# A change to a kernel

A Trainium2 kernel in raw Bass. Each change is traced through the code before it is run; then its result is given, and at the end why.

## The inputs

From the reference program:

~~~python
kernel_name = 'mk_gps_d2_gnn_r16_f355c3'
~~~

The reference program's inputs, by name, type and shape:

~~~text
x: float32 [625, 768]
src: int32 [10000]
dst: int32 [10000]
edge_type_3: int32 [10000]
node_type_3: int32 [625]
L0_gnn_node_emb: float32 [3, 128]
L0_gnn_w_rel1: float32 [3, 896, 896]
L0_gnn_w_root1: float32 [896, 896]
L0_gnn_b1: float32 [896]
L0_gnn_w_rel2: float32 [3, 896, 768]
L0_gnn_w_root2: float32 [896, 768]
L0_gnn_b2: float32 [768]
L0_gnn_w_rel3: float32 [3, 768, 768]
L0_gnn_w_root3: float32 [768, 768]
L0_gnn_b3: float32 [768]
L0_mix_W_qkv: float32 [768, 2304]
L0_mix_b_qkv: float32 [2304]
L0_mix_W_proj: float32 [768, 768]
L0_mix_b_proj: float32 [768]
L0_mix_random_features: float32 [256, 64]
L0_ffn_w_fc: float32 [192, 768]
L0_ffn_b_fc: float32 [192]
L0_ffn_w_proj: float32 [768, 192]
L0_ffn_b_proj: float32 [768]
L0_ffn_alpha_e: float32 [3]
L0_ffn_alpha_r: float32 [3]
L1_gnn_W: float32 [768, 768]
L1_gnn_b: float32 [768]
L1_mix_W_qkv: float32 [768, 2304]
L1_mix_W_proj: float32 [768, 768]
L1_mix_b_proj: float32 [768]
L1_mix_gamma: float32 [768]
L1_mix_beta: float32 [768]
L1_mix_random_features: float32 [256, 64]
L1_ffn_Wg_s: float32 [1, 768, 1536]
L1_ffn_Wu_s: float32 [1, 768, 1536]
L1_ffn_Wd_s: float32 [1, 1536, 768]
L1_ffn_Wg_r: float32 [8, 768, 1536]
L1_ffn_Wu_r: float32 [8, 768, 1536]
L1_ffn_Wd_r: float32 [8, 1536, 768]
L1_ffn_W_router: float32 [768, 8]
L1_ffn_expert_bias: float32 [8]
~~~

## The kernel

This version passes the check below. Parts that the changes do not touch are left out, as marked.

~~~python
from contextlib import ExitStack
import numpy as np
import concourse.bass as bass
from concourse import mybir
F32 = mybir.dt.float32
F32R = mybir.dt.float32r
BF16 = mybir.dt.bfloat16
F16 = mybir.dt.float16
I32 = mybir.dt.int32
U32 = mybir.dt.uint32
ALU = mybir.AluOpType
ACT = mybir.ActivationFunctionType
AX = mybir.AxisListType
P = 128
NODES = 625
TT = (NODES + P - 1) // P
TS = [min(P, NODES - P * t) for t in range(TT)]
ROWS = [(t, 0, P) for t in range(TT - 1)] + [(TT - 1, 0, 112), (TT - 1, 112, TS[TT - 1])]
HN = 314
NT = 2 * HN
D = 768
KD = D // P
# ... lines 23 to 29 left out
HEADS = 12
PAIRS = HEADS // 2
DH = 64
VW = 2 * DH + 2
MF = 256
# ... lines 35 to 39 left out
WE_MIX, WE_GNN, WE_MOE = KD * 256, K1 * 256, KD * 384
RING_SLOTS = 2
# ... lines 42 to 54 left out
class Stream:
    def __init__(self, ring, chunks):
        self.ring, self.chunks, self.base = ring, chunks, len(ring.parts)
        ring.parts += [len(parts) for _, _, parts in chunks]
# ... lines 59 to 62 left out
    def views(self, n):
        kt, cols, _ = self.chunks[n]
        slot = (self.base + n) % RING_SLOTS
        return [b[:, slot, 0:kt * cols].rearrange("p (k c) -> p k c", c=cols) for b in (self.ring.hi, self.ring.lo)]
def load_chunk(sp, st, n):
    g, ring = st.base + n, st.ring
    kt, cols, parts = st.chunks[n]
    if g >= RING_SLOTS:
        sp.wait_ge(ring.lo_done, g - RING_SLOTS + 1)
    dst = ring.raw[:, g % RING_SLOTS, 0:kt * cols].rearrange("p (k c) -> p k c", c=cols)
    for c0, c1, src in parts:
        sp.dma_start(dst[:, :, c0:c1], src).then_inc(ring.loaded[g % RING_SLOTS], 16)
# ... lines 75 to 77 left out
def stream_loads(sp, st, first=RING_SLOTS):
    for n in range(first, len(st.chunks)):
# ... lines 80 to 82 left out
def ring_high(act, st, n):
    if n == len(st.chunks):
        act.wait_ge(*st.freed[n - RING_SLOTS])
        return ring_high(act, st.next, 0)
    if n >= RING_SLOTS:
        act.wait_ge(*st.freed[n - RING_SLOTS])
    g, ring = st.base + n, st.ring
    size = st.chunks[n][0] * st.chunks[n][1]
    act.wait_ge(ring.loaded[g % RING_SLOTS], ring.landed(g))
    act.activation(ring.hi[:, g % RING_SLOTS, 0:size], ring.raw[:, g % RING_SLOTS, 0:size], ACT.Copy).then_inc(ring.hi_done, 1)
def ring_low(dve, st, n):
    if n == len(st.chunks):
        return ring_low(dve, st.next, 0)
    g, ring = st.base + n, st.ring
    size = st.chunks[n][0] * st.chunks[n][1]
    raw, hi, lo = [b[:, g % RING_SLOTS, 0:size] for b in (ring.raw, ring.hi, ring.lo)]
    dve.wait_ge(ring.hi_done, g + 1)
    dve.tensor_tensor(lo, raw, hi.bitcast(F32), ALU.subtract).then_inc(ring.lo_done, 1)
# ... lines 101 to 105 left out
def attend_chunks(w_qkv):
    pw = weight_view(w_qkv)
    chunks = {}
    for c, n in enumerate(V_CHUNK):
        chunks[n] = (KD, 256, [(0, 256, pw[:, :, 2 * D + c * 256:2 * D + (c + 1) * 256])])
    for p, n in enumerate(PAIR_CHUNK):
        chunks[n] = (KD, 256, [(0, P, pw[:, :, p * P:(p + 1) * P]), (P, 2 * P, pw[:, :, D + p * P:D + (p + 1) * P])])
    return [chunks[n] for n in range(len(chunks))]
# ... lines 114 to 117 left out
def rgcn_chunks(w_rel, w_root):
    d_in, d_out = w_root.shape
    sides, chunks = (w_rel[0], w_rel[1], w_rel[2], w_root), []
    for c, w in column_cuts(d_out):
        for group in (sides[0:2], sides[2:4]) if w == P else [(m,) for m in sides]:
            chunks.append((d_in // P, w * len(group),
                           [(w * i, w * (i + 1), weight_view(m)[:, :, c:c + w]) for i, m in enumerate(group)]))
    return chunks
def split_product(pe, out, lhs, rhs, first, last):
    for i, (a, b) in enumerate(((0, 0), (0, 1), (1, 0))):
        mm = pe.matmul(out, lhs[a], rhs[b], start=(first and i == 0), stop=(last and i == 2))
    return mm
def split_product_wide(pe, bank_pair, lhs, rhs, first, last):
    for i, (a, b) in enumerate(((0, 0), (0, 1), (1, 0))):
# ... lines 132 to 166 left out
    link(dve.tensor_tensor(k.rstd[:], k.rstd[:], k.tmp5[:], ALU.mult))
VALUE_LEADS = (0, 1, 2, 7, 3)
LEAD_CHUNKS = 4
def phase_attend(k, name, second, rf=None):
    FUNC = ACT.Exp if second else ACT.Relu
    KV_SCALE = 1.0 / MF if second else 1.0 / (DH * MF)
# ... lines 173 to 179 stand in the diff
        rfin = early[:, 1024:1024 + 2 * DH].rearrange("p (a d) -> p a d", a=2) if second else k.features_in
        qk = k.sb(f"{name}_qk", [P, 2, 2, NT], F32R)
        phik = k.sb(f"{name}_phik", [P, TT, 2, 512], F32R)
        phiq = k.sb(f"{name}_phiq", [P, 4, 2, NT], F32R)
        at_f = feature_major(k.a)
        kv = k.sb(f"{name}_kv", [P, 2, 4, P], F32R)
# ... lines 186 to 191 stand in the diff
            sqf = scratch[:, 2 * NT:4 * NT].rearrange("p (a n) -> p a n", a=2)
            den = scratch[:, 4 * NT:5 * NT]
            sq = k.sb(f"{name}_sq", [P, 2, 2, NT], F32R)
            nh = k.sb(f"{name}_nh", [P, 512], F32R)
            tiny = k.sb(f"{name}_tiny", [P, 1], F32)
            k.x_dram = k.nc.dram_tensor("x_dram", (NODES, D), F32).ap()
        else:
            bv, bq, bp = k.v_bias, k.qk_bias, k.out_bias
# ... lines 200 to 206 stand in the diff
        block = ctx.enter_context(k.nc.Block())
        KEYS, QUERIES = 1, 0
        qk_pair = {KEYS: k.pair[1], QUERIES: k.pair[2]}
        def qk_count(p, a):
            return 2 * p + (1 if a == KEYS else 2)
        def key_bank(t):
            return k.banks[6 + t % 2][0:TS[t], 0:512]
# ... lines 214 to 219 stand in the diff
        def own(hd):
            return slice(hd * DH, (hd + 1) * DH)
        def other(hd):
            return slice((1 - hd) * DH, (2 - hd) * DH)
        def num_pair(hd):
            return k.pair[0] if hd == 0 else k.pair[3 if second else 1]
# ... lines 226 to 232 left out
        def _(pool):
            k.clear_last(pool)
            def square_low(p):
                for a in (KEYS, QUERIES):
                    pool.wait_ge(s["sq_hi"], qk_count(p, a))
                    if p >= 1:
                        if a == KEYS:
                            pool.wait_ge(s["pk_mm"], TT * p)
                        else:
                            pool.wait_ge(s["pq_mm"], 4 * p)
# ... lines 243 to 248 left out
        def _(pe):
            def values(c):
                pe.wait_ge(*st.split(V_CHUNK[c]))
                wh = st.views(V_CHUNK[c])
                for t in range(TT):
                    i = c * TT + t
                    if second and i < TT - 1:
                        continue
# ... lines 257 to 267 left out
            def project_unit(p, u):
                if p == PAIRS:
                    return
                a, j = (KEYS, QUERIES)[u // KD], u % KD
                n = PAIR_CHUNK[p]
                if u == 0:
                    pe.wait_ge(*st.split(n))
                    if p >= 2 and second:
                        pe.wait_ge(s["kv_f"], p - 1)
                    elif p >= 2:
                        pe.wait_ge(s["num_f"], 2 * (p - 2) + 1)
                mm = split_product_wide(pe, qk_pair[a], [w[:, j, a * P:(a + 1) * P] for w in st.views(n)],
                                        lambda b, h: k.xt[:, j, b, h * HN:(h + 1) * HN], j == 0, j == KD - 1)
                if j == KD - 1:
                    mm.then_inc(s["qk_mm"], 1)
            def features_k(p):
                pe.wait_ge(s["qk_lo"], qk_count(p, KEYS))
                for t in range(TT):
# ... lines 286 to 288 left out
                    if t < 2 and p >= 1:
                        pe.wait_ge(s["pq_hi"] if second else s["pq_lo"], 4 * p)
                        if second:
                            pe.wait_ge(s["den_f"], 2 * p - 1)
                            pe.wait_ge(s["num_f"], 2 * p - 1)
# ... lines 294 to 298 left out
                    for hd in range(2):
                        out = key_bank(t)[:, hd * MF:(hd + 1) * MF]
# ... lines 301 to 304 left out
                    project_unit(p + 1, t)
                project_unit(p + 1, TT)
            def features_q(p):
                for m in range(4):
                    i = p * 4 + m
                    if m == 0:
# ... lines 311 to 313 left out
                        elif second:
                            pe.wait_ge(s["den_f"], 2 * p)
                            pe.wait_ge(s["num_f"], 2 * p)
                        else:
                            pe.wait_ge(s["num_f"], 2 * p)
                    if m == 1:
                        pe.wait_ge(s["pk_hi"] if second else s["pk_lo"], TT * (p + 1))
                    if m >= 2:
                        pe.wait_ge(s["pq_hi"] if second else s["pq_lo"], i - 1)
                    pair = query_pair(m)
                    hd, e = divmod(m, 2)
                    for a in range(2):
                        for h in range(2):
                            mm = pe.matmul(pair[:, h, 0:HN], rf2[:, a, e * P:(e + 1) * P],
                                           qk[:, QUERIES, hd, h * HN:(h + 1) * HN],
                                           start=(a == 0), stop=(a == 1 and not second))
                    if second:
                        if m == 0:
                            pe.wait_ge(s["sq_lo"], qk_count(p, QUERIES))
                        for a in range(2):
                            for h in range(2):
                                mm = pe.matmul(pair[:, h, 0:HN], nh[:, m * P:(m + 1) * P],
                                               sq[:, QUERIES, a, h * HN:(h + 1) * HN], start=False, stop=(a == 1))
                    mm.then_inc(s["pq_mm"], 1)
                    if second and m < 3:
                        project_unit(p + 1, KD + m)
# ... lines 340 to 351 stand in the diff
                        for a in range(2):
                            mm = pe.matmul(kv_bank(hd)[:, e, :], phik[0:TS[t], t, a, m * P:(m + 1) * P],
                                           vt[0:TS[t], t, 2 * p + hd, :], start=(t == 0 and a == 0),
# ... lines 355 to 363 stand in the diff
                                                    lambda b, h: phiq[:, m, b, h * HN:(h + 1) * HN],
                                                    m == 2 * hd, m == 2 * hd + 1)
                            continue
                        for b in range(2):
                            for h in range(2):
                                mm = pe.matmul(num_pair(hd)[:, h, 0:HN], kv[:, 0, m, :], phiq[:, m, b, h * HN:(h + 1) * HN],
                                               start=(m == 2 * hd and b == 0), stop=(m == 2 * hd + 1 and b == 1))
                    mm.then_inc(s["at_mm"], 1)
# ... lines 372 to 377 left out
            for a in range(2):
                mm = pe.transpose(k.banks[7][0:DH, a * P:(a + 1) * P], rfin[:, a, :], k.ident[:])
            mm.then_inc(s["rf_turned"], 1)
            for u in range(2 * KD):
                project_unit(0, u)
            values(2)
            pe.wait_ge(s["rf_ready"], 1)
            for p in range(PAIRS):
# ... lines 386 to 393 stand in the diff
            if second:
                act.dma_start(rfin, rf.rearrange("(a p) d -> p a d", p=P)).then_inc(s["rf_in"], 16)
            def v_high(i):
                c, t = divmod(i, TT)
                dst = vt[0:TS[t], t, 4 * c:4 * c + 4, 0:DH]
# ... lines 399 to 404 left out
                act.activation(dst, src.rearrange("p (h d) -> p h d", d=DH), ACT.Copy).then_inc(s["v_hi"], 1)
            def qk_high(p, a, heads=(0, 1)):
                act.wait_ge(s["qk_mm"], qk_count(p, a))
                if p >= 1:
                    if a == KEYS:
                        act.wait_ge(s["pk_mm"], TT * p)
                    else:
                        act.wait_ge(s["pq_mm"], 4 * p)
                for hd in heads:
                    src, dst = qk_pair[a][own(hd), :, 0:HN], halves(qk[own(hd), a, hd, :])
                    if second:
                        ins = act.activation(dst, src, ACT.Copy)
                    else:
                        ins = act.activation(dst, src, ACT.Identity, bias=bq[own(hd), a * PAIRS + p:a * PAIRS + p + 1])
# ... lines 419 to 428 left out
            if not second:
                ring_high(act, st, 1)
            for i in range(2 * TT):
                v_high(i)
                if i % TT == TT - 1:
                    ring_high(act, st, 2 + i // TT)
# ... lines 435 to 438 left out
            if second:
# ... lines 440 to 443 left out
                ring_high(act, st, 4)
            else:
                ring_high(act, st, 4)
                v_high(2 * TT)
                v_high(2 * TT + 1)
            for i in range(2 * TT + 2, 3 * TT):
                v_high(i)
            for p in range(PAIRS):
                for t in range(TT):
# ... lines 453 to 459 stand in the diff
                        elif p >= 1:
                            act.wait_ge(s["pq_lo"], 4 * p)
                        act.activation(pf[0:TS[t], t % 2, 0:512], key_bank(t), FUNC).then_inc(s["pk_f"], 1)
                    act.activation(phik[0:TS[t], t, 0, :], key_bank(t), FUNC).then_inc(s["pk_hi"], 1)
                    if not second and p >= 1 and t in (1, 2):
# ... lines 465 to 467 left out
                for m in range(4):
                    i = p * 4 + m
                    src = query_pair(m)[:, :, 0:HN]
                    act.wait_ge(s["pq_mm"], i + 1)
                    if p >= 1 and m == 0:
                        act.wait_ge(s["at_mm"], 2 * p)
                    if second:
                        if m >= 2:
                            act.wait_ge(s["pq_lo"], i - 1)
                        else:
                            act.wait_ge(s["pk_lo"], TT * (p + 1))
                        act.activation(halves(pf[:, m % 2, :]), src, FUNC).then_inc(s["pq_f"], 1)
                    act.activation(halves(phiq[:, m, 0, :]), src, FUNC).then_inc(s["pq_hi"], 1)
                    if m == 0 and p + 1 < PAIRS and not second:
# ... lines 482 to 503 stand in the diff
                    if p >= 1:
                        act.wait_ge(s["at_out"], p)
                    for n, hd in enumerate((1, 0)):
                        act.wait_ge(s["at_mm"], 2 * p + n + 1)
                        act.activation(halves(den[own(hd), :]), num_pair(hd)[other(hd), :, 0:HN], ACT.Identity,
                                       bias=tiny[other(hd), 0:1]).then_inc(s["den_f"], 1)
                    if p + 1 < PAIRS:
                        squares(p + 1, QUERIES)
                else:
                    for n, hd in enumerate((1, 0)):
                        act.wait_ge(s["at_mm"], 2 * p + n + 1)
                        act.activation(halves(at_f[own(hd), p, :]), num_pair(hd)[other(hd), :, 0:HN], ACT.Copy)\
                            .then_inc(s["at_out"], 1)
# ... lines 517 to 536 stand in the diff
                dve.tensor_tensor(dst, src.rearrange("p (h d) -> p h d", d=DH), hi, ALU.subtract).then_inc(s["v_lo"], 1)
            def values(c):
                for i in range(c * TT, (c + 1) * TT):
                    t = i - c * TT
                    if not second:
                        dve.wait_ge(s["v_mm"], i + 1)
# ... lines 543 to 552 left out
            def qk_low(p, a, heads=(0, 1)):
                for hd in heads:
                    dve.wait_ge(s["qk_hi"], 2 * qk_count(p, a) - 1 + hd)
                    src, hi = qk_pair[a][own(hd), :, 0:HN], halves(qk[own(hd), a, hd, :].bitcast(F32))
                    lo = halves(qk[other(hd), a, hd, :])
                    if second:
                        ins = dve.tensor_tensor(lo, src, hi, ALU.subtract)
                    else:
                        ins = dve.scalar_tensor_tensor(lo, src, bq[own(hd), a * PAIRS + p:a * PAIRS + p + 1], hi,
# ... lines 562 to 564 left out
            def normalise(p):
                dve.wait_ge(s["num_f"], 2 * p + 2)
                dve.tensor_tensor(at_f[:, p, :], at_f[:, p, :], den, ALU.mult).then_inc(s["at_out"], 1)
            if not second:
                ring_low(dve, st, 1)
            values(0)
            ring_low(dve, st, 2)
            values(1)
            ring_low(dve, st, 3)
            dve.wait_ge(s["rf_turned"], 1)
            for hd in range(2):
                ins = dve.tensor_copy(rff[own(hd), :], k.banks[7][0:DH, 0:MF])
# ... lines 577 to 582 left out
            if second:
                v_low(2 * TT)
                v_low(2 * TT + 1)
                ring_low(dve, st, 4)
                for i in range(2 * TT + 2, 3 * TT):
                    v_low(i)
            else:
                ring_low(dve, st, 4)
                values(2)
            for p in range(PAIRS):
                for t in range(TT):
                    dve.wait_ge(s["pk_hi"], p * TT + t + 1)
                    hi = phik[0:TS[t], t, 0, :].bitcast(F32)
                    if second:
                        ins = dve.tensor_tensor(phik[0:TS[t], t, 1, :], pf[0:TS[t], t % 2, 0:512], hi, ALU.subtract)
                    else:
                        ins = dve.scalar_tensor_tensor(phik[0:TS[t], t, 1, :], key_bank(t), 0.0, hi, ALU.max, ALU.subtract)
                    ins.then_inc(s["pk_lo"], 1)
                    if second and p >= 1 and t < 4:
                        quarter = den[:, t * (NT // 4):(t + 1) * (NT // 4)]
                        if t == 0:
                            dve.wait_ge(s["den_f"], 2 * p)
# ... lines 605 to 613 left out
                for m in range(4):
                    dve.wait_ge(s["pq_hi"], p * 4 + m + 1)
                    hi = phiq[:, m, 0, :].bitcast(F32)
                    if second:
                        ins = dve.tensor_tensor(phiq[:, m, 1, :], pf[:, m % 2, :], hi, ALU.subtract)
                    else:
                        ins = dve.scalar_tensor_tensor(halves(phiq[:, m, 1, :]), query_pair(m)[:, :, 0:HN], 0.0, halves(hi),
                                                       ALU.max, ALU.subtract)
# ... lines 622 to 652 stand in the diff
                    at_part = halves(at_f[own(hd), p, :])
                    dve.wait_ge(s["at_out"], 2 * p + n + 1)
                    dve.tensor_tensor(at_part, num_pair(hd)[own(hd), :, 0:HN], at_part, ALU.add).then_inc(s["num_f"], 1)
                if second:
                    for n, hd in enumerate((1, 0)):
                        dve.wait_ge(s["at_mm"], 2 * p + n + 1)
                        dve.tensor_copy(halves(at_f[own(hd), p, :]), num_pair(hd)[own(hd), :, 0:HN]).then_inc(s["num_f"], 1)
# ... lines 660 to 667 left out
def phase_project(k, name, src, dst, edge_type, node_emb, node_type):
    flat = k.psum[:].rearrange("p b n -> p (b n)")
    with ExitStack() as ctx:
        k.begin(ctx)
        st = k.streams[name]
# ... lines 673 to 685 left out
        own = k.sb("own_type", [P, 1], F32)
        spare = k.a[:].rearrange("p t d -> p (t d)")
        cuts = np.cumsum([0, RELS * ET, 2 * (STEPS + 1), ET, STEPS + 1, STEPS, SW, NT, NT]).tolist()
        part = [slice(a, b) for a, b in zip(cuts, cuts[1:])]
# ... lines 690 to 711 left out
        def _(sp):
# ... lines 713 to 724 left out
            for i, e in enumerate((src, dst, edge_type)):
# ... lines 726 to 731 left out
        def _(pool):
            k.clear_last(pool)
            pool.iota(own[:], [[0, 1]], base=0, channel_multiplier=1,
# ... lines 735 to 738 left out
        def _(pe):
            def check():
                pe.wait_ge(s["ones_r"], 1)
                pe.wait_ge(s["decoded"], TT)
                for r in range(RELS):
                    for u in range(TT):
                        for h in range(2):
                            pe.matmul(k.pair[0][:, h, 0:HN], k.ones[:], k.C[:, r, u, h * HN:(h + 1) * HN],
# ... lines 747 to 773 left out
            for c in range(3):
                pe.wait_ge(*st.split(c))
                wh = st.views(c)
                for t in range(TT):
                    i = c * TT + t
                    if i < PROJ_BANKS:
                        continue
# ... lines 781 to 795 left out
            for t in range(TT):
                for h in range(2):
                    mm = pe.matmul(k.pair[2][:, h, 0:HN], k.ones[:], k.C[:, 0, t, h * HN:(h + 1) * HN],
                                   start=(t == 0), stop=(t == TT - 1))
        @block.scalar
        def _(act):
            for t in range(KD):
                act.activation(at[:, t, 0, :], at_f[:, t, :], ACT.Copy).then_inc(s["t_hi"], 1)
            ring_high(act, st, 1)
# ... lines 805 to 808 left out
            for t in range(TT):
# ... lines 810 to 812 left out
                act.activation(quot[:, t % 2, :], raw[:, t % 2, :], ACT.Identity, bias=shift[:, 0:1],
                               scale=1.0 / BASE).then_inc(s["quot"], 1)
# ... lines 815 to 817 left out
                act.activation(quot2[:, t % 2, :], upper[:, t % 2, :], ACT.Identity, bias=shift[:, 0:1],
                               scale=1.0 / BASE).then_inc(s["quot2"], 1)
                if t == 2:
                    ring_high(act, st, 2)
# ... lines 822 to 825 left out
            ring_high(act, st, 3)
        @block.vector
        def _(dve):
# ... lines 829 to 857 left out
            def type_rows():
                dve.wait_ge(s["own_made"], 1)
                for g in range(1, 4):
                    rows = slice(32 * g, 32 * (g + 1))
                    ins = dve.tensor_scalar(own[rows, :], own[rows, :], -32.0 * g, None, ALU.add)
# ... lines 863 to 865 left out
                dve.tensor_scalar(k.kind_rows[:, 0:NODES], type_f, own[:, 0:1], None, ALU.is_equal)
# ... lines 867 to 884 left out
            def steps_to_take():
# ... lines 886 to 888 left out
                link(dve.tensor_reduce(b, k.pair[0][:, :, 0:HN], AX.XY, ALU.add))
# ... lines 890 to 900 left out
            def count_again():
                steps_to_take()
                dve.memset(checks[:, 1:2], 0.0).then_inc(s["added"], TT + 1)
                hot_rows(slice(0, 1))
# ... lines 905 to 924 left out
            ring_low(dve, st, 1)
            for step in range(EARLY):
                decode(step)
            for i in range(3 * TT):
# ... lines 929 to 938 left out
                if i in (TT, 2 * TT):
                    ring_low(dve, st, 1 + i // TT)
# ... lines 941 to 948 left out
BASE = 256
# ... lines 950 to 986 left out
def phase_start(k, src, dst, edge_type, b_qkv, b_proj, rf):
    flat = k.psum[:].rearrange("p b n -> p (b n)")
    with ExitStack() as ctx:
# ... lines 990 to 1015 left out
        def _(sp):
            for i, e in enumerate((src, dst, edge_type)):
# ... lines 1018 to 1031 left out
        def _(pool):
# ... lines 1033 to 1039 left out
            pool.memset(k.ident[:], 0.0).then_inc(s["consts"], 1)
            pool.wait_ge(s["consts"], 1)
            pool.affine_select(out=k.ident[:], in_=k.ident[:], compare_op=ALU.not_equal, fill=1.0, base=0,
                               pattern=[[-1, P]], channel_multiplier=1).then_inc(s["consts"], 1)
        @block.vector
        def _(dve):
# ... lines 1046 to 1051 left out
            def strips(g):
                at = slice(g * GROUP, (g + 1) * GROUP)
# ... lines 1054 to 1056 left out
            def low(i):
                t, j0, j1 = X_TURNS[i]
                dve.wait_ge(s["hi_done"], i + 1)
                at = slice(t * P, t * P + TS[t])
# ... lines 1061 to 1095 left out
            ring_low(dve, k.streams["m0"], 0)
# ... lines 1097 to 1107 left out
        def _(act):
            def hot(n):
# ... lines 1110 to 1114 left out
                act.activation(src_hot[:, n % UNROLL, :], away[:, i % 2, :], ACT.Relu, bias=weight[:, 0, n:n + 1],
                               scale=minus[:, 1, n:n + 1]).then_inc(s["act_hot"], 1)
# ... lines 1117 to 1125 left out
            ring_high(act, k.streams["m0"], 0)
# ... lines 1127 to 1139 left out
        def _(pe):
            def turn(i):
# ... lines 1142 to 1147 left out
                for j in range(j0, j1):
                    mm = pe.transpose(k.banks[7][:, (j - j0) * P:(j - j0) * P + TS[t]], xn[0:TS[t], t, j * P:(j + 1) * P],
                                      k.ident[0:TS[t], 0:TS[t]])
# ... lines 1151 to 1156 left out
            for i in range(3):
                mm = pe.transpose(edges_t[:, i, :], edges_r[:, i, :], k.ident[0:ET, 0:ET])
# ... lines 1159 to 1177 left out
def rgcn_plan(d_out):
    cuts, jobs, chunk_of, y_of, y_jobs = column_cuts(d_out), [], {}, {}, []
    chunks = 0
    for c, (_, w) in enumerate(cuts):
        groups = [(0, 1), (2, 3)] if w == P else [(0,), (1,), (2,), (3,)]
        for group in groups:
            for i, r in enumerate(group):
                chunk_of[c, r] = (chunks, i * w)
            rels = [r for r in group if r < RELS]
            if rels:
                for i, r in enumerate(rels):
                    y_of[c, r] = (len(y_jobs), i * w)
                y_jobs.append((c, rels))
            chunks += 1
# ... lines 1192 to 1203 left out
def phase_rgcn(k, name, h_in, h_out, d_in, d_out, bias, layer, led=0):
# ... lines 1205 to 1208 left out
    with ExitStack() as ctx:
        k.begin(ctx)
        st = k.streams[name]
# ... lines 1212 to 1235 left out
        for job in jobs:
            n = chunk_of[job[1], job[2]][0]
            if job[0] != "G" and n not in seen:
                seen.add(n)
                if layer == 0 and n + 1 < len(st.chunks):
                    begins[job] = n + 1
        ends = {chunk_of[c, r][0]: (kind, c, r) for kind, c, r in jobs if kind != "G"}
        splits = {job: n + RING_SLOTS for n, job in ends.items() if n + RING_SLOTS <= len(st.chunks)}
# ... lines 1244 to 1265 left out
        def _(pe):
            def sum_counts(r):
                if r == 2:
                    pe.wait_ge(s["sum_read"], 2)
                for t in range(TT):
                    for h in range(2):
                        mm = pe.matmul(k.pair[2 + r % 2][:, h, 0:HN], k.ones[:], k.C[:, r, t, h * HN:(h + 1) * HN],
                                       start=(t == 0), stop=(t == TT - 1))
                mm.then_inc(s["sum_mm"], 1)
            def embed_products(n):
                w = st.chunks[n][1]
# ... lines 1277 to 1279 left out
                for a, v in enumerate(st.views(n)):
# ... lines 1281 to 1285 left out
            for job in jobs:
                kind, c, r = job
                n, off = chunk_of[c, r]
                if kind == "Y":
# ... lines 1290 to 1309 left out
                    continue
                for m in range(cuts[c][1] // P):
                    i = g_at[c, r] + m
                    pair = k.pair[2 + i % 2]
# ... lines 1314 to 1317 left out
                    if kind == "G":
                        v, col = y_of[c, r]
                        pe.wait_ge(s["y_lo"], TT * (v + 1))
                        for t in range(TT):
                            for a in range(2):
                                for h in range(2):
                                    mm = pe.matmul(pair[:, h, 0:HN], y[0:TS[t], v % 2, t, a, col + m * P:col + (m + 1) * P],
                                                   k.C[0:TS[t], r, t, h * HN:(h + 1) * HN],
                                                   start=(t == 0 and a == 0), stop=(t == TT - 1 and a == 1))
                    else:
                        pe.wait_ge(*st.split(n))
                        cols = slice(off + m * P, off + (m + 1) * P)
                        wh = [v[:, :, cols] for v in st.views(n)]
                        for j in range(full):
                            mm = split_product_wide(pe, pair, [v[:, j, :] for v in wh],
                                                    lambda b_, h: h_in(j)[:, b_, h * HN:(h + 1) * HN], j == 0, j == kt - 1)
                        if layer == 0:
                            pe.wait_ge(s["ew_lo"], n + 1)
                            for h in range(2):
                                mm = pe.matmul(pair[:, h, 0:HN], ew[0:TYPE_ROWS, n % 2, cols],
# ... lines 1338 to 1345 left out
        def _(act):
            def embed_high(n):
                w = st.chunks[n][1]
# ... lines 1349 to 1382 left out
        def _(dve):
# ... lines 1384 to 1404 left out
            for job in jobs:
# ... lines 1406 to 1422 left out
                ms = cuts[c][1] // P
# ... lines 1424 to 1456 left out
        mm = pe.transpose(banks[j // 4][:, (j % 4) * P:(j % 4) * P + TS[t]], src[0:TS[t], j * P:(j + 1) * P],
                          k.ident[0:TS[t], 0:TS[t]])
    return mm
def turned_high(act, k, t, banks):
    for bank, (j0, j1) in zip(banks, ((0, 4), (4, KD))):
        src = bank[:, 0:(j1 - j0) * P].rearrange("p (j n) -> p j n", n=P)[:, :, 0:TS[t]]
        ins = act.activation(k.xt[:, j0:j1, 0, t * P:t * P + TS[t]], src, ACT.Copy)
    return ins
def turned_low(dve, k, t, banks):
    for bank, (j0, j1) in zip(banks, ((0, 4), (4, KD))):
        src = bank[:, 0:(j1 - j0) * P].rearrange("p (j n) -> p j n", n=P)[:, :, 0:TS[t]]
        at = slice(t * P, t * P + TS[t])
        ins = dve.tensor_tensor(k.xt[:, j0:j1, 1, at], src, k.xt[:, j0:j1, 0, at].bitcast(F32), ALU.subtract)
# ... lines 1470 to 1491 left out
def phase_last_layer_ffn(k, name, h_in, bias, w_fc, b_fc, w_proj, b_proj, alpha_e, alpha_r, led):
# ... lines 1493 to 1496 left out
    with ExitStack() as ctx:
        k.begin(ctx)
        st = k.streams[name]
# ... lines 1500 to 1525 left out
        bp = early[:, 0, :]
# ... lines 1527 to 1573 left out
        def _(sp):
# ... lines 1575 to 1581 left out
            sp.dma_start(bp[HP:HP + 1, :], b_proj.rearrange("(o d) -> o d", o=1)).then_inc(s["ffn_in"], 16)
# ... lines 1583 to 1736 left out
        def _(act):
# ... lines 1738 to 1748 left out
            def normal(n):
                t0, t1 = PARTS[n]
                act.wait_ge(s["shift_made"], n + 1)
                for t in range(t0, t1):
# ... lines 1753 to 1755 left out
                    act.activation(xn(t)[0:ts, :], k.x[0:ts, t, :], ACT.Identity, bias=k.shift[0:ts, t:t + 1],
                                   scale=k.rstd[0:ts, t:t + 1]).then_inc(s["xn_ready"], 1)
# ... lines 1758 to 1766 left out
            def tanh(u):
                c0, c1, g = UNITS_H[u]
                act.wait_ge(s["g_in"], u + 1)
                act.activation(th[u], sq[u], ACT.Tanh, scale=GELU_C).then_inc(s["g_tanh"], 1)
# ... lines 1771 to 1778 left out
            def normal2(n):
                t0, t1 = PARTS[n]
                act.wait_ge(s["shift2_made"], n + 1)
                for t in range(t0, t1):
                    ts = TS[t]
                    act.activation(k.a[0:ts, t, :], k.x[0:ts, t, :], ACT.Identity, bias=k.shift[0:ts, t:t + 1],
                                   scale=k.rstd[0:ts, t:t + 1]).then_inc(s["xn2_ready"], 1)
# ... lines 1786 to 1792 left out
            for n, (kind, c, r) in enumerate(body):
# ... lines 1794 to 1807 left out
                if n == PREP_AT + PREPS:
                    act.activation(w1[HP:HP + 1, 0, 0, :], bp[HP:HP + 1, :], ACT.Copy).then_inc(s["row_hi"], 1)
# ... lines 1810 to 1829 left out
            act.wait_ge(*st.freed[len(st.chunks) - 1])
# ... lines 1831 to 1841 left out
        def _(dve):
# ... lines 1843 to 1912 left out
            def scale(n):
# ... lines 1914 to 2041 left out
        second = lambda j: hb[:, j, :, :]
# ... lines 2043 to 2047 left out
def phase_mix_out(k, name, b_proj, gamma, beta, x_src, bias, router, shared):
    UNITS = 3 * TT
    BANKS = 6
    with ExitStack() as ctx:
        k.begin(ctx)
        st = k.streams[name]
# ... lines 2054 to 2061 left out
        bp, gm, bt, bg = [rows[:, i, :] for i in range(4)]
# ... lines 2063 to 2146 left out
        def _(act):
# ... lines 2148 to 2155 left out
            def normal(n):
                t0, t1 = PARTS[n]
                act.wait_ge(s["shift3_made"], n + 1)
                for t in range(t0, t1):
                    ts = TS[t]
                    act.activation(y_sb[0:ts, t, :], k.x[0:ts, t, :], ACT.Identity, bias=k.shift[0:ts, t:t + 1],
                                   scale=k.rstd[0:ts, t:t + 1]).then_inc(s["xn3_ready"], 1)
# ... lines 2163 to 2165 left out
            def again(t):
# ... lines 2167 to 2169 left out
                act.activation(y_sb[0:TS[t], t, :], k.x[0:TS[t], t, :], ACT.Identity, bias=shift[0:TS[t], t:t + 1],
                               scale=k.rstd[0:TS[t], t:t + 1]).then_inc(s["xn_made"], 1)
# ... lines 2172 to 2176 left out
            for i in range(UNITS):
                c, t = divmod(i, TT)
                act.wait_ge(s["u_mm"], i + 1)
                act.activation(y[0:TS[t], t, 0, c * 256:(c + 1) * 256], unit_bank(i)[0:TS[t], 0:256], ACT.Copy,
                               scale=dinv[0:TS[t], t:t + 1]).then_inc(s["y_hi"], 1)
# ... lines 2182 to 2204 left out
        def _(dve):
# ... lines 2206 to 2246 left out
            def scale(n):
# ... lines 2248 to 2321 left out
GC = 384
# ... lines 2323 to 2334 left out
def load_shared(sp, k, src, i):
    dst = shared_raw(k, i).rearrange("p (k c) -> p k c", c=GC)
    sp.dma_start(dst, src[i]).then_inc(k.moe_loaded[i % RAW], 16)
# ... lines 2338 to 2372 left out
        before = k.sb(f"{name}_before", [P, 2, EXPERTS + 1], F32)
# ... lines 2374 to 2765 left out
CH_ELEMS = KD // 2 * CH_COLS
# ... lines 2767 to 2773 left out
RAWS = 6
# ... lines 2775 to 2789 left out
def load_preset(sp, k, weights, i):
    src = routed_chunk(weights, i)
    at = i % RAWS
    dst = k.moe_raw[:, at * CH_ELEMS:(at + 1) * CH_ELEMS].rearrange("p (k c) -> p k c", k=src.shape[1])
    sp.dma_start(dst, src).then_inc(k.moe_loaded[LOADED_BY[at]], 16)
# ... lines 2795 to 2797 left out
def phase_routed_experts(k, name, routed, shared):
    with ExitStack() as ctx:
# ... lines 2800 to 2854 left out
        def _(sp):
            def load(weights, i):
                src = routed_chunk(weights, i)
                dst = raw[i % RAWS].rearrange("p (k c) -> p k c", k=src.shape[1])
                sp.dma_start(dst, src).then_inc(loaded[i % RAWS], 16)
# ... lines 2860 to 2879 left out
            for i, r in enumerate((1, 2, 4)):
                wait_low(sp, last, NC - RAWS + r)
                take_wait(sp)
                dst = k.moe_raw[:, i * WE_MOE:(i + 1) * WE_MOE].rearrange("p (k c) -> p k c", c=GC)
                sp.dma_start(dst, src[i]).then_inc(k.last_loaded[i], 16)
# ... lines 2885 to 2930 left out
        def _(act):
# ... lines 2932 to 2948 left out
            def job_out(j):
                act.wait_ge(s["now_made"], j + 2)
                act.wait_ge(s["y_mm"], j + 1)
                act.activation(y[:, 0:DC], y_bank(0)[:, 0:DC], ACT.Copy, scale=w_now[:, 0:1]).then_inc(s["y_act"], 1)
                wait_used(act, j, NC - 1)
                act.activation(y[:, DC:D], y_bank(1)[:, 0:DC], ACT.Copy, scale=w_now[:, 0:1]).then_inc(s["y_act"], 1)
# ... lines 2955 to 3293 left out
        after, between = RING * CH_ELEMS + SPL * WE_MOE, SPL * WE_MOE
# ... lines 3295 to 3473 left out
    def sb(self, name, shape, dt):
        return self.inner.enter_context(self.nc.sbuf_tensor(name, shape, dt))
# ... lines 3476 to 3489 left out
        psum = ctx.enter_context(nc.psum_tensor("psum", [P, 8, 512], F32))
        k.psum = psum
        k.banks = [psum[:, b, :] for b in range(8)]
        k.pair = [psum[:, 2 * b:2 * b + 2, :] for b in range(4)]
# ... lines 3494 to 3496 left out
        k.ident = k.sb("ident", [P, P], F32)
# ... lines 3498 to 3524 left out
        for st, after in zip(in_order, in_order[1:]):
# ... lines 3526 to 3561 left out
~~~

## The check

Each version is built for the chip and then run in the instruction-level simulator with its race detector on. The run must end, and the outputs must be finite and agree with the reference within bounds. A version can fail by a data race, a semaphore race, a deadlock, NaN or inf, wrong values, a read of memory that it has not written, or a refusal by the build. The simulator fills memory that was never written with NaN and refuses most reads of bytes that still belong to an earlier tile.

## Change 1, to the kernel above

~~~diff
--- before.py
+++ after.py
@@ -173,7 +173,8 @@
     with ExitStack() as ctx:
         k.begin(ctx)
         st = k.streams[name]
-        vt = k.sb(f"{name}_v", [P, TT, HEADS, VW], F32R)
+        vw, lo_at = (VW, DH + 2) if second else (P, DH)
+        vt = k.sb(f"{name}_v", [P, TT, HEADS, vw], F32R)
         early = k.a[:].rearrange("p t d -> p (t d)")
         vf = early[:, 0:512].rearrange("p (a n) -> p a n", a=2)
         rff = early[:, 512:512 + MF]
@@ -186,6 +187,7 @@
         kvf = k.sb(f"{name}_kvf", [P, 4, P], F32)
         kvt = k.sb(f"{name}_kvt", [P, 4, DH], F32)
         rf2 = k.sb(f"{name}_rf2", [P, 2, MF], F32R)
+        by_value = None if second else k.sb(f"{name}_by_value", [P, 2, MF], F32)
         if second:
             scratch = k.x[:].rearrange("p t d -> p (t d)")
             pf = scratch[:, 0:2 * NT].rearrange("p (a n) -> p a n", a=2)
@@ -200,7 +202,7 @@
         s = signals(k, name, (
             "saved", "rf_in", "chain", "ones_set", "rf_turned", "rf_bd", "rf_hi", "rf_ready", "v_mm", "v_f", "v_hi",
             "v_lo", "qk_mm", "qk_hi", "qk_lo", "sq_hi", "sq_lo", "pk_mm", "pk_f", "pk_hi", "pk_lo",
-            "pq_mm", "pq_f", "pq_hi", "pq_lo", "kv_mm", "kv_part", "kv_f", "kv_hi", "kv_lo", "at_mm", "den_f", "num_f",
+            "pq_mm", "pq_f", "pq_hi", "pq_lo", "by_mm", "by_act", "by_dve", "kv_mm", "kv_part", "kv_f", "kv_hi", "kv_lo", "at_mm", "den_f", "num_f",
             "at_out"))
         st.freed.update({n: (s["v_mm"], TT * (c + 1)) for c, n in enumerate(V_CHUNK)})
         st.freed.update({n: (s["qk_mm"], 2 * (p + 1)) for p, n in enumerate(PAIR_CHUNK)})
@@ -214,6 +216,8 @@
         def query_pair(m):
             return k.pair[0] if m % 2 == 0 else k.pair[3]
         def kv_bank(hd):
+            if not second:
+                return k.pair[1][:, hd, MF:2 * MF].rearrange("p (e v) -> p e v", v=P)
             return k.pair[1][:, hd, 0:2 * VW].rearrange("p (e v) -> p e v", v=VW)
         def value_bank(i):
             return k.banks[VALUE_LEADS[i] if second and i < TT else i % 2]
@@ -340,12 +344,30 @@
                     elif m == 1:
                         for u in range(KD, KD + 3):
                             project_unit(p + 1, u)
+            def by_values(p):
+                for hd in (1, 0):
+                    for t in range(TT):
+                        for a in range(2):
+                            mm = pe.matmul(k.pair[1][:, hd, 0:MF], vt[0:TS[t], t, 2 * p + hd, :],
+                                           phik[0:TS[t], t, a, hd * MF:(hd + 1) * MF], start=(t == 0 and a == 0),
+                                           stop=(t == TT - 1 and a == 1))
+                    mm.then_inc(s["by_mm"], 1)
+            def turn_values(p, hd):
+                if hd == 1:
+                    pe.wait_ge(s["by_act"], p + 1)
+                else:
+                    pe.wait_ge(s["by_dve"], p + 1)
+                for e in range(2):
+                    mm = pe.transpose(kv_bank(hd)[:, e, :], by_value[:, hd, e * P:(e + 1) * P], k.ident[:])
+                mm.then_inc(s["kv_mm"], 1)
             def keys_values(p):
                 pe.wait_ge(s["pk_lo"], TT * (p + 1))
                 if p + 1 < PAIRS:
                     pe.wait_ge(s["sq_hi"] if second else s["qk_lo"], qk_count(p + 1, KEYS))
                 elif p >= 1:
                     pe.wait_ge(s["kv_f"] if second else s["num_f"], p if second else 2 * p - 1)
+                if not second:
+                    return by_values(p)
                 for m in range(4):
                     hd, e = divmod(m, 2)
                     for t in range(TT):
@@ -355,9 +377,13 @@
                                            stop=(t == TT - 1 and a == 1))
                 mm.then_inc(s["kv_mm"], 1)
             def attend(p):
-                pe.wait_ge(s["kv_lo"], p + 1)
+                pe.wait_ge(s["kv_lo"], p + 1 if second else 2 * p + 1)
                 pe.wait_ge(s["pq_lo"], 4 * (p + 1))
-                for hd in (1, 0):
+                if not second:
+                    pe.wait_ge(s["kv_f"], 2 * p + 2)
+                for n, hd in enumerate((1, 0)):
+                    if not second:
+                        pe.wait_ge(s["kv_lo"], 2 * p + n + 1)
                     for m in (2 * hd, 2 * hd + 1):
                         if second:
                             mm = split_product_wide(pe, num_pair(hd), [kv[:, a, m, :] for a in range(2)],
@@ -386,8 +412,15 @@
                 features_k(p)
                 features_q(p)
                 keys_values(p)
-                for u in range(KD + 3, 2 * KD):
-                    project_unit(p + 1, u)
+                if second:
+                    for u in range(KD + 3, 2 * KD):
+                        project_unit(p + 1, u)
+                else:
+                    turn_values(p, 1)
+                    project_unit(p + 1, KD + 3)
+                    turn_values(p, 0)
+                    project_unit(p + 1, KD + 4)
+                    project_unit(p + 1, KD + 5)
                 attend(p)
         @block.scalar
         def _(act):
@@ -453,7 +486,7 @@
                     i = p * TT + t
                     act.wait_ge(s["pk_mm"], i + 1)
                     if p >= 1 and t == 0:
-                        act.wait_ge(s["kv_mm"], p)
+                        act.wait_ge(s["kv_mm"], p if second else 2 * p)
                     if second:
                         if t >= 2:
                             act.wait_ge(s["pk_lo"], i - 1)
@@ -482,22 +515,35 @@
                         qk_high(p + 1, KEYS, (1,))
                     if m == 0 and p + 1 < PAIRS and second:
                         squares(p + 1, KEYS)
-                if p + 5 <= len(st.chunks):
+                    if m == 0 and not second and p + 5 <= len(st.chunks):
+                        ring_high(act, st, p + 5)
+                if second and p + 5 <= len(st.chunks):
                     ring_high(act, st, p + 5)
-                act.wait_ge(s["kv_mm"], p + 1)
-                if p >= 1:
-                    act.wait_ge(s["kv_f"], p)
-                for hd in range(2):
-                    ins = act.activation(kvt[:, 2 * hd:2 * hd + 2, :], kv_bank(hd)[:, :, DH + 2:VW], ACT.Copy, scale=KV_SCALE)
-                ins.then_inc(s["kv_part"], 1)
-                act.wait_ge(s["kv_f"], p + 1)
                 if second:
-                    ins = act.activation(kv[:, 0, :, :], kvf[:], ACT.Copy)
+                    act.wait_ge(s["kv_mm"], p + 1)
+                    if p >= 1:
+                        act.wait_ge(s["kv_f"], p)
+                    for hd in range(2):
+                        ins = act.activation(kvt[:, 2 * hd:2 * hd + 2, :], kv_bank(hd)[:, :, DH + 2:VW], ACT.Copy,
+                                             scale=KV_SCALE)
+                    ins.then_inc(s["kv_part"], 1)
+                    act.wait_ge(s["kv_f"], p + 1)
+                    act.activation(kv[:, 0, :, :], kvf[:], ACT.Copy).then_inc(s["kv_hi"], 1)
                 else:
-                    for hd in range(2):
+                    act.wait_ge(s["by_mm"], 2 * p + 1)
+                    act.activation(by_value[:, 1, :], k.pair[1][:, 1, 0:MF], ACT.Copy).then_inc(s["by_act"], 1)
+                    for n, hd in enumerate((1, 0)):
                         ms = slice(2 * hd, 2 * hd + 2)
-                        ins = act.activation(kv[:, 0, ms, own(hd)], kvf[:, ms, own(hd)], ACT.Copy)
-                ins.then_inc(s["kv_hi"], 1)
+                        act.wait_ge(s["kv_mm"], 2 * p + n + 1)
+                        if p >= 1:
+                            act.wait_ge(s["kv_f"], 2 * p)
+                        act.activation(kvt[:, ms, :], kv_bank(hd)[:, :, DH:P], ACT.Copy, scale=KV_SCALE).then_inc(s["kv_part"], 1)
+                        if n == 1:
+                            continue
+                        act.wait_ge(s["kv_f"], 2 * p + 1)
+                        act.activation(kv[:, 0, ms, own(hd)], kvf[:, ms, own(hd)], ACT.Copy).then_inc(s["kv_hi"], 1)
+                    act.wait_ge(s["kv_f"], 2 * p + 2)
+                    act.activation(kv[:, 0, 0:2, own(0)], kvf[:, 0:2, own(0)], ACT.Copy).then_inc(s["kv_hi"], 1)
                 if p + 1 < PAIRS and second:
                     qk_high(p + 1, QUERIES)
                 if second:
@@ -517,20 +563,18 @@
         @block.vector
         def _(dve):
             link = Link(dve, s["chain"])
-            dve.memset(vt[:, :, :, DH + 1:DH + 2].bitcast(F32), 0.0)
-            dve.memset(kvf[:], 0.0)
             if second:
+                dve.memset(vt[:, :, :, DH + 1:DH + 2].bitcast(F32), 0.0)
+                dve.memset(kvf[:], 0.0)
                 dve.memset(tiny[:], 1e-6)
                 dve.memset(nh[:].bitcast(F32), 0.0)
-            ins = dve.memset(vt[:, :, :, DH:DH + 1].bitcast(F32), 1.0)
-            if second:
-                link(ins)
+                link(dve.memset(vt[:, :, :, DH:DH + 1].bitcast(F32), 1.0))
                 for hd in range(2):
                     ins = dve.memset(nh[own(hd), hd * MF:(hd + 1) * MF].bitcast(F32), -0.5)
-            link(ins)
+                link(ins)
             def v_low(i):
                 c, t = divmod(i, TT)
-                dst = vt[0:TS[t], t, 4 * c:4 * c + 4, DH + 2:VW]
+                dst = vt[0:TS[t], t, 4 * c:4 * c + 4, lo_at:vw]
                 hi = vt[0:TS[t], t, 4 * c:4 * c + 4, 0:DH].bitcast(F32)
                 src = value_bank(i)[0:TS[t], 0:256] if second else vf[0:TS[t], i % 2, :]
                 dve.wait_ge(s["v_hi"], i + 1)
@@ -622,31 +666,40 @@
                     ins.then_inc(s["pq_lo"], 1)
                     if m == 0 and p + 1 < PAIRS and not second:
                         qk_low(p + 1, KEYS, (1,))
-                if p + 5 <= len(st.chunks):
+                    if m == 1 and not second and p + 5 <= len(st.chunks):
+                        ring_low(dve, st, p + 5)
+                if second and p + 5 <= len(st.chunks):
                     ring_low(dve, st, p + 5)
-                if not second and p < TT:
-                    dve.tensor_tensor(k.x[0:TS[p], p, :], k.x[0:TS[p], p, :], bp[0:TS[p], :], ALU.add)
-                dve.wait_ge(s["kv_part"], p + 1)
-                if p >= 1:
-                    dve.wait_ge(s["kv_lo"], p)
-                    dve.wait_ge(s["kv_hi"], p)
-                for hd in range(2):
-                    ms = slice(2 * hd, 2 * hd + 2)
-                    ins = dve.scalar_tensor_tensor(kvf[:, ms, own(hd)], kv_bank(hd)[:, :, 0:DH], KV_SCALE, kvt[:, ms, :],
-                                                   ALU.mult, ALU.add)
-                    if second:
+                if second:
+                    dve.wait_ge(s["kv_part"], p + 1)
+                    if p >= 1:
+                        dve.wait_ge(s["kv_lo"], p)
+                        dve.wait_ge(s["kv_hi"], p)
+                    for hd in range(2):
+                        ms = slice(2 * hd, 2 * hd + 2)
+                        dve.scalar_tensor_tensor(kvf[:, ms, own(hd)], kv_bank(hd)[:, :, 0:DH], KV_SCALE, kvt[:, ms, :],
+                                                 ALU.mult, ALU.add)
                         ins = dve.tensor_scalar(kvf[:, ms, other(hd)], kv_bank(hd)[:, :, DH:DH + 1].broadcast_to([P, 2, DH]),
                                                 KV_SCALE, None, ALU.mult)
-                ins.then_inc(s["kv_f"], 1)
-                dve.wait_ge(s["kv_hi"], p + 1)
-                if second:
-                    ins = dve.tensor_tensor(kv[:, 1, :, :], kvf[:], kv[:, 0, :, :].bitcast(F32), ALU.subtract)
+                    ins.then_inc(s["kv_f"], 1)
+                    dve.wait_ge(s["kv_hi"], p + 1)
+                    dve.tensor_tensor(kv[:, 1, :, :], kvf[:], kv[:, 0, :, :].bitcast(F32), ALU.subtract).then_inc(s["kv_lo"], 1)
                 else:
-                    for hd in range(2):
+                    dve.wait_ge(s["by_mm"], 2 * p + 2)
+                    dve.tensor_copy(by_value[:, 0, :], k.pair[1][:, 0, 0:MF]).then_inc(s["by_dve"], 1)
+                    for n, hd in enumerate((1, 0)):
                         ms = slice(2 * hd, 2 * hd + 2)
-                        ins = dve.tensor_tensor(kv[:, 0, ms, other(hd)], kvf[:, ms, own(hd)],
-                                                kv[:, 0, ms, own(hd)].bitcast(F32), ALU.subtract)
-                ins.then_inc(s["kv_lo"], 1)
+                        dve.wait_ge(s["kv_part"], 2 * p + n + 1)
+                        if p >= 1:
+                            dve.wait_ge(s["kv_lo"], 2 * p)
+                            dve.wait_ge(s["kv_hi"], 2 * p)
+                        dve.scalar_tensor_tensor(kvf[:, ms, own(hd)], kv_bank(hd)[:, :, 0:DH], KV_SCALE, kvt[:, ms, :],
+                                                 ALU.mult, ALU.add).then_inc(s["kv_f"], 1)
+                        dve.wait_ge(s["kv_hi"], 2 * p + n + 1)
+                        dve.tensor_tensor(kv[:, 0, ms, other(hd)], kvf[:, ms, own(hd)],
+                                          kv[:, 0, ms, own(hd)].bitcast(F32), ALU.subtract).then_inc(s["kv_lo"], 1)
+                    if p < TT:
+                        dve.tensor_tensor(k.x[0:TS[p], p, :], k.x[0:TS[p], p, :], bp[0:TS[p], :], ALU.add)
                 if p + 1 < PAIRS and second:
                     qk_low(p + 1, QUERIES)
                 for n, hd in enumerate((1, 0) if not second else ()):
~~~

### Trace

**Step 1. Hunks in order.**
- `vt` in the first phase narrows from VW=130 to P=128 columns per head, with `lo_at`=64.
- New SBUF `by_value` [P,2,256] F32, first phase only.
- New semaphores `by_mm`, `by_act`, `by_dve`.
- `kv_bank(hd)` in the first phase becomes columns 256:512 of bank 2+hd.
- PE: `by_values` and `turn_values` are added. `keys_values` returns early, `attend` gets new counts, and the projection units are interleaved with the turns.
- ACT: the phik wait becomes 2p, `ring_high` moves to m==0, and the kv part is split per head.
- DVE: the ones and `kvf` memsets and the link become second-only. `v_low` uses `lo_at:vw`, `ring_low` moves to m==1, the kv part is split per head, and the residual add moves later.

**Step 2. Shapes of the new product.** Can `vt` be the stationary operand? `vt[0:TS[t], t, 2p+hd, :]` is [TS,128] and `phik[..., hd*MF:(hd+1)*MF]` is [TS,256], both F32R. The output `k.pair[1][:, hd, 0:MF]` is [128,256] fp32, which is 1024 B and inside one bank. K is 128, or 113 for t=4. The ten matmuls start at t=0,a=0 and stop at t=4,a=1. The accumulation adds the phik hi and lo parts. Output row v is a hi value for 0:64 and a lo value for 64:128. The transpose of `by_value[:, hd, e*P:(e+1)*P]` gives [feature, v] in `kv_bank(hd)[:, e, :]`, and 256 columns split into e=2, v=128. Input, identity and output are all fp32. DVE then adds columns 0:DH times KV_SCALE to `kvt`, which holds DH:P times KV_SCALE. That is the former sum.

**Step 3. Removed memsets.** Who still reads the ones column, the zero column or the other half of `kvf`? `kv_bank(hd)[:, :, DH:DH + 1]` is read only under `second`. In the first phase `kvf` is read only as `kvf[:, ms, own(hd)]`, written just before. All 128 `vt` columns per head are written: 0:64 by `v_high` and 64:128 by `v_low`, rows 0:TS, and the matmul reads the same rows. `kv[:,0,ms,:]` gets `own` from ACT and `other` from DVE. The dropped `link(ins)` guarded only those memsets; the body of `Link` is left out, and no printed line waits on `chain` by a number.

**Step 4. Banks 2 and 3 before `by_values(p)`.** `project_unit(p+1,0..5)` writes keys into pair[1] during `features_k(p)`. `by_values` follows `wait_ge(qk_lo, 2(p+1)+1)`; the increment of `qk_lo` is on left-out lines that the diff does not change. For p=5 there are no keys, and the wait is `num_f` ≥ 9: hd=1 of p=4, the DVE read of pair[1], which comes after ACT's `at_out`. For p=0 the wait is `qk_lo` ≥ 3.

**Step 5. Bank collisions inside the block.** hd=1 runs first, into bank 3, and `by_mm` becomes 2p+1. ACT copies bank 3 while PE fills bank 2. At 2p+2 DVE copies bank 2. `turn_values(p,1)` writes bank 3 after `by_act` p+1, when ACT's read is complete. `turn_values(p,0)` writes bank 2 after `by_dve` p+1. ACT reads bank 3 after `kv_mm` 2p+1, and DVE reads it only after `kv_part` 2p+1. ACT reads bank 2 only after `kv_f` 2p+1, which DVE's read of bank 3 raises. DVE reads bank 2 after `kv_part` 2p+2. The units KD+3..KD+5 write pair[2], banks 4 and 5. No bank has two engines at once.

**Step 6. `attend` onto the same banks.** In the first phase `num_pair(1)` is pair[1], both banks, columns 0:314, which overlaps columns 256:314 of `kv_bank`. Could hd=1 start while head 0 is still being read from bank 2? The first wait, `kv_lo` 2p+1, would permit it. The added `pe.wait_ge(s["kv_f"], 2 * p + 2)` does not: `kv_f` reaches 2p+2 when DVE has read bank 2, and that followed ACT's `kv_part`. For hd=0 the wait is `kv_lo` 2p+2, with `kv_hi` 2p+2 behind it. Its output pair[0] was released by `pq_lo` 4(p+1).

**Step 7. Counts by hand.** p=0: `by_mm` 1,2; `by_act` 1; `by_dve` 1; `kv_mm` 1,2; `kv_part` 1,2; `kv_f` 1,2; `kv_hi` 1,2; `kv_lo` 1,2. ACT: kvt(head 1), wait `kv_f` 1, hi(head 1), wait `kv_mm` 2, kvt(head 0), wait `kv_f` 2, hi(head 0). DVE: wait `kv_part` 1, kvf, wait `kv_hi` 1, lo, wait `kv_part` 2, kvf, wait `kv_hi` 2, lo. At p=3 the values are 7,8 with reuse waits of 6. At p=5 they are 11,12 with reuse waits of 10, and `project_unit(6,…)` returns at once. Each semaphore has a single incrementing engine.

**Step 8. Reuse across pairs.** Is `by_value` rewritten under a transpose? ACT's next write waits for `by_mm` 2p+3 and DVE's for 2p+4. PE issues both after the transposes, and the Trainium skill's TensorE page states that matmuls complete in program order. `phik` of p+1 waits for `kv_mm` ≥ 2(p+1), after every `by_values(p)` matmul. `kvt` waits for `kv_f` 2p, and `kvf` for `kv_lo` and `kv_hi` 2p. ACT's `kv` write for p+1 waits through `kv_mm`, after `attend(p)`; DVE's is behind it through `kv_part`. The same-engine DVE read of fresh `kvf` is covered by `kv_hi`, which ACT raises only after `kv_f`, so the missing fence warned of on the VectorE page does not bite.

**Step 9. Moved ring steps.** Can ACT block at m==0? The map is on left-out lines; the passing order suggests chunk p+5 takes the slot of chunk p+3, which for p≥1 would be pair p. Its `qk_mm` 2(p+1) was reached before `attend(p-1)`. For p=0 chunk 3 would be V chunk 2, multiplied before the loop. The load needs `lo_done` for chunk p+3, produced two trips earlier. DVE's `ring_low` at m==1 waits for `hi_done`, which ACT posts at m==0 without needing DVE's m==1. At p=4, n=9 goes to the next stream, once on each engine. Per-engine ring order is unchanged.

**Step 10. Cycles.** PE's turn 0 needs `by_dve`, which needs DVE past m=3 and `by_mm` 2p+2, all already issued by PE. `attend` needs `kv_f` 2p+2, which needs `kv_mm` 2p+2, issued before it. Nothing points back.

**Step 11. Space and the rest.** `by_value` adds 2048 B and `vt` drops 480 B, a net 1568 B. The second phase allocates 12,100 B in `sq`, `nh` and `tiny` that the first does not. The total is not formable. Three semaphores are added; the allocation scheme is left out. The residual add touches only `k.x` and `bp`, later than before.

**Step 12. Forecast.** No fault is found. The riskiest access is `attend`'s write over columns 256:314 of bank 2, closed by `wait_ge(s["kv_f"], 2 * p + 2)`. What remains is unseen: space, the semaphore supply and the chunk map. The version is expected to pass.

Verdict before the run: it passes the check (chance of passing: 86 in 100).

### Result

The version passed the check. It also gave the right result on a Trainium2 chip.

## Why change 1 passed

A near version failed with a data race:

~~~text
PsumBankConflict: PSUM bank conflict (core 0): PE WRITE(psum) and the earlier Activation READ(psum) both use PSUM bank 2, partitions 0-31, and nothing orders them: the earlier instruction is Activation instruction #94 and engine PE is only synchronized with Activation instructions through #93.
Prior Instruction I-2473 : ACT Activation wait:S[m0_kv_mm]>=2 out=[dt.float32@m0_kvt_set:[[256, 128], [1, 128]]] in=[dt.float32@psum_set+1344:[[4096, 128], [128, 2], [1, 64]], 0, 0.00006103515625, 0] func=ActivationFunctionType.Copy  update:S[m0_kv_part]++1
[cut]
~~~

From that version to this one:

~~~diff
--- before.py
+++ after.py
@@ -380,4 +380,6 @@
                 pe.wait_ge(s["kv_lo"], p + 1 if second else 2 * p + 1)
                 pe.wait_ge(s["pq_lo"], 4 * (p + 1))
+                if not second:
+                    pe.wait_ge(s["kv_f"], 2 * p + 2)
                 for n, hd in enumerate((1, 0)):
                     if not second:
~~~

The tightest place is the start of `attend(p)` in the first phase. `num_pair(1)` is `k.pair[1]`, so the hd=1 products write columns 0:314 of banks 2 and 3. `kv_bank(0)` sits in bank 2, columns 256:512, and is the last head drained.

The wait `kv_lo` ≥ 2p+1 covers head 1 only. It reaches ACT through the first `kv_hi`, which ACT issues before its head-0 read of bank 2. The near version had just that wait and `pq_lo`. Its message names ACT #94, waiting `m0_kv_mm` ≥ 2 and reading `psum_set+1344`. That is 1024+256+64: bank 2, column 320, the `kvt` copy for head 0 at p=0. PE was ordered only through #93.

That copy reads 320:384 and 448:512, which PE's columns 0:314 never touch, so the conflict is by bank. The PSUM skill page and the message agree: different engines on one bank and quadrant need an order, whatever the columns.

`pe.wait_ge(s["kv_f"], 2 * p + 2)` supplies it. DVE raises that count after its own head-0 read, which follows `kv_part` 2p+2, raised by ACT's read. DVE's read at columns 256:320 would also overlap PE's bytes; the message does not name that pair.

The trace in hindsight. The forecast was right. Step 6 decided it: it asked whether hd=1 could start while head 0 was still being read, saw that `kv_lo` 2p+1 permits it, and closed it with `kv_f` 2p+2. The near run confirms the first half, and the pass of this version, which differs only by that wait, confirms the second. Recounted: 2048 − 480 = 1568 B; 10048 + 2048 + 4 = 12100 B; `num_f` ≥ 9 at p=5 is hd=1 of p=4. Step 9 rested on a guess at the left-out chunk map, step 4 on left-out `qk_lo` increments, step 3 on the left-out body of `Link`, and step 11 left space and semaphore supply open. The pass settles that none of these stops this version; the chip run gave the right result.

To carry over. When one wait per pair is split into one per head, check every PSUM bank that the next product writes against the last head's readers on each engine, by bank and not by column.
